# A change to a kernel

A Trainium2 kernel in Tile for eight cores. Each change is traced through the code before it is run; then its result is given, and at the end why.

## The inputs

From the reference program:

~~~python
kernel_name = 'mk_conv_preact_d1_conv_nhwc256_868303'
_drawn_inputs = setup_float32
def setup_float32(seed: int = 0):
    np.random.seed(seed)
    _w = jnp.asarray
    def _rec_inputs():
        import jax
        import jax.numpy as jnp
        _gk = jax.random.key(0)
        x = 7.22e-05 + 1 * jax.random.normal(jax.random.fold_in(_gk, 1), (32, 32, 32, 256), jnp.float32)
        return x
    x = _rec_inputs()
    def _L0_conv_setup():
        import jax, jax.numpy as jnp
        import numpy as np
        C = 256
        key = jax.random.key(0)
        ks = jax.random.split(key, 9)
        B, H, W = (32, 32, 32)
        s = C ** (-0.5)
        inputs = jax.random.normal(ks[0], (B, H, W, C), jnp.float32)
        Wq = jax.random.normal(ks[1], (C, C), jnp.float32) * s
        Wk = jax.random.normal(ks[2], (C, C), jnp.float32) * s
        Wv = jax.random.normal(ks[3], (C, C), jnp.float32) * s
        Wo = jax.random.normal(ks[4], (C, C), jnp.float32) * s
        bq = jnp.zeros((C,), jnp.float32)
        bk = jnp.zeros((C,), jnp.float32)
        bv = jnp.zeros((C,), jnp.float32)
        bo = jnp.zeros((C,), jnp.float32)
        return {'inputs': inputs, 'Wq': Wq, 'bq': bq, 'Wk': Wk, 'bk': bk, 'Wv': Wv, 'bv': bv, 'Wo': Wo, 'bo': bo}
    _L0_conv_all = _L0_conv_setup()
    _L0_conv_in = {k: v for k, v in _L0_conv_all.items() if k in ('Wq', 'bq', 'Wk', 'bk', 'Wv', 'bv', 'Wo', 'bo', )}
    del _L0_conv_all
    return {
        "x": x,
        "L0_conv_Wq": _L0_conv_in["Wq"],
        "L0_conv_bq": _L0_conv_in["bq"],
        "L0_conv_Wk": _L0_conv_in["Wk"],
        "L0_conv_bk": _L0_conv_in["bk"],
        "L0_conv_Wv": _L0_conv_in["Wv"],
        "L0_conv_bv": _L0_conv_in["bv"],
        "L0_conv_Wo": _L0_conv_in["Wo"],
        "L0_conv_bo": _L0_conv_in["bo"],
    }
def setup_float32(seed=0):
    import zlib
    import numpy as np
    out = dict(_drawn_inputs(seed))
    spreads = {'L0_conv_bq': (0.0, 0.8),
     'L0_conv_bk': (0.0, 0.8),
     'L0_conv_bv': (0.0, 0.1),
     'L0_conv_bo': (0.0, 0.1)}
    factors = {}
    for name, (base, spread) in spreads.items():
        noise = np.random.default_rng([zlib.crc32(name.encode()), seed]).standard_normal(out[name].shape)
        drawn = base * np.exp(spread * noise) if base else spread * noise
        out[name] = jnp.asarray(drawn.astype(out[name].dtype))
    for name, factor in factors.items():
        out[name] = (out[name] * factor).astype(out[name].dtype)
    return out
def setup_inputs():
    return {k: jnp.asarray(v).astype(jnp.bfloat16) for k, v in setup_float32(0).items()}
~~~

## The kernel

This version passes the check below.

~~~python
from contextlib import ExitStack
import concourse.bass as bass
import concourse.tile as tile
from concourse import mybir
from concourse.kernels.custom_comms import collective
from concourse.libnrt import (
    PhysicalAddress,
    get_dma_mask_from_physical,
    logical_to_physical_core_id,
)
F32 = mybir.dt.float32
BF16 = mybir.dt.bfloat16
ALU = mybir.AluOpType
ACT = mybir.ActivationFunctionType
ET = mybir.EngineType
N_CORES = 8
B = 4
C = 256
T = 1024
VW = 264
QT = 256
NU = B * T // QT
DEN_LO, DEN_HI = 1e-25, 1e25
def input_shard_spec():
    return {"x": (("core_a", "core_b", "hbm"), None, None, None)}
def _phys(arm, rank):
    base = arm.logical - arm.logical % 8
    return logical_to_physical_core_id(base + rank, arm.node_id_4 & 1, trn_type="TRN2")
def kernel(tc, ins, outs):
    nc = tc.nc
    x, out = ins["x"], outs[0]
    x_rows = x[:, :, :, :].rearrange("b h w c -> b (h w) c")
    x_d = x_rows.rearrange("b (j p) c -> b p j c", p=128)
    out_d = out[:, :, :, :].rearrange("b h w c -> b (h w) c").rearrange(
        "(r b) (q j p) c -> b q p r j c", b=B, p=128, j=2)
    with ExitStack() as es:
        const = es.enter_context(tc.sbuf_pool(name="const", bufs=1))
        big = es.enter_context(tc.sbuf_pool(name="big", bufs=1))
        work = es.enter_context(tc.sbuf_pool(name="work", bufs=2))
        ppool = es.enter_context(tc.sbuf_pool(name="ppool", bufs=3))
        small = es.enter_context(tc.sbuf_pool(name="small", bufs=4))
        ps_s = es.enter_context(tc.psum_pool(name="ps_s", bufs=2))
        ps_o = es.enter_context(tc.psum_pool(name="ps_o", bufs=2))
        ps_p = es.enter_context(tc.psum_pool(name="ps_p", bufs=2))
        xn = [big.tile([128, 8, C], BF16, name=f"xn{b}") for b in range(B)]
        xT = [big.tile([128, 2, T], BF16, name=f"xT{b}") for b in range(B)]
        wq = const.tile([128, 2, C], BF16, name="wq")
        wk = const.tile([128, 2, C], BF16, name="wk")
        wv = const.tile([128, 2, C], BF16, name="wv")
        wo = const.tile([128, 2, C], BF16, name="wo")
        rows = const.tile([1, 3, C], BF16, name="rows")
        for i in range(4):
            (nc.sync, nc.scalar)[i % 2].dma_start(out=xn[0][:, 2 * i:2 * i + 2, :],
                                                  in_=x_d[0][:, 2 * i:2 * i + 2, :])
        for t, nm, eng in ((wq, "L0_conv_Wq", nc.sync), (wk, "L0_conv_Wk", nc.scalar),
                           (wv, "L0_conv_Wv", nc.sync), (wo, "L0_conv_Wo", nc.scalar)):
            eng.dma_start(out=t[:], in_=ins[nm][:, :].rearrange("(k p) c -> p k c", p=128))
        for i, nm in enumerate(("L0_conv_bq", "L0_conv_bv", "L0_conv_bo")):
            nc.sync.dma_start(out=rows[:, i, :], in_=ins[nm][None, :])
        for b in range(1, B):
            nc.sync.dma_start_transpose(out=xT[b][:], in_=x_rows[b])
        for b in range(1, B):
            nc.sync.dma_start(out=xn[b][:], in_=x_d[b])
        warm = const.tile([128, 512], BF16, name="warm")
        nc.vector.memset(warm[:], 0.0)
        ident = const.tile([128, 128], BF16, name="ident")
        nc.gpsimd.memset(ident[:], 1.0)
        nc.gpsimd.affine_select(out=ident[:], in_=ident[:], pattern=[[-1, 128]], base=0,
                                channel_multiplier=1, compare_op=ALU.is_equal, fill=0.0)
        gmat = const.tile([128, 16, 8], F32, name="gmat")
        nc.gpsimd.memset(gmat[:], 1.0 / 8.0)
        nc.gpsimd.affine_select(out=gmat[:], in_=gmat[:], pattern=[[-8, 16], [0, 8]], base=0,
                                channel_multiplier=1, compare_op=ALU.is_ge, fill=0.0)
        nc.gpsimd.affine_select(out=gmat[:], in_=gmat[:], pattern=[[8, 16], [0, 8]], base=7,
                                channel_multiplier=-1, compare_op=ALU.is_ge, fill=0.0)
        ones = const.tile([128, 128], BF16, name="ones")
        nc.vector.memset(ones[:], 1.0)
        mhalf = const.tile([128, 2], F32, name="mhalf")
        nc.vector.memset(mhalf[:], -0.5)
        vt = [big.tile([128, 8, VW], BF16, name=f"vt{i}") for i in range(2)]
        for v in vt:
            nc.vector.memset(v[:, :, C:C + 1], 1.0)
        mm = const.tile([128, 2, C], BF16, name="mm")
        wp = const.tile([128, 2, C], BF16, name="wp")
        ucol = const.tile([128, 2], F32, name="ucol")
        bb = const.tile([128, C], F32, name="bb")
        wT = {}
        def w_transpose(nm, w, eng):
            t = const.tile([128, 2, C], BF16, name=f"w{nm}T")
            pt = ps_o.tile([128, 2, C], BF16, name="pt", tag="o")
            for e in range(2):
                for k in range(2):
                    nc.tensor.transpose(pt[:, e, k * 128:(k + 1) * 128],
                                        w[:, k, e * 128:(e + 1) * 128], ident[:])
            if eng is nc.scalar:
                eng.copy(out=t[:], in_=pt[:])
            else:
                eng.tensor_copy(out=t[:], in_=pt[:])
            wT[nm] = t
        def w_product(dst, lt, rt, eng):
            pm = ps_o.tile([128, 2, C], F32, name="pm", tag="o")
            for c in range(2):
                for e in range(2):
                    nc.tensor.matmul(pm[:, c, :], lhsT=lt[:, e, c * 128:(c + 1) * 128],
                                     rhs=rt[:, e, :], start=(e == 0), stop=(e == 1))
            if eng is nc.scalar:
                eng.copy(out=dst[:], in_=pm[:])
            else:
                eng.tensor_copy(out=dst[:], in_=pm[:])
        def u_col():
            pb = ps_o.tile([128, 2], F32, name="pb", tag="o")
            for e in range(2):
                nc.tensor.matmul(pb[:, e:e + 1], lhsT=rows[:, 0, e * 128:(e + 1) * 128],
                                 rhs=ones[0:1, 0:1], start=True, stop=True)
            bqc = const.tile([128, 2], BF16, name="bqc")
            nc.vector.tensor_copy(out=bqc[:], in_=pb[:])
            pu = ps_o.tile([128, 2], F32, name="pu", tag="o")
            for c in range(2):
                for e in range(2):
                    nc.tensor.matmul(pu[:, c:c + 1], lhsT=wT["k"][:, e, c * 128:(c + 1) * 128],
                                     rhs=bqc[:, e:e + 1], start=(e == 0), stop=(e == 1))
            nc.vector.tensor_copy(out=ucol[:], in_=pu[:])
        def b_row():
            pbv = ps_o.tile([128, 2, 128], F32, name="pbv", tag="o")
            for e in range(2):
                nc.tensor.matmul(pbv[:, e, :], lhsT=rows[:, 1, e * 128:(e + 1) * 128],
                                 rhs=ones[0:1, :], start=True, stop=True)
            bvs = const.tile([128, 2, 128], BF16, name="bvs")
            nc.vector.tensor_copy(out=bvs[:], in_=pbv[:])
            pbb = ps_o.tile([128, C], F32, name="pbb", tag="o")
            for e in range(2):
                nc.tensor.matmul(pbb[:], lhsT=bvs[:, e, :], rhs=wo[:, e, :], start=(e == 0), stop=False)
            nc.tensor.matmul(pbb[:], lhsT=ones[0:1, :], rhs=rows[:, 2, :], start=False, stop=True)
            nc.vector.tensor_copy(out=bb[:], in_=pbb[:])
        def group(mv, scale):
            pg = ps_o.tile([128, 2, 2], F32, name="pg", tag="o")
            nc.tensor.matmul(pg[:].rearrange("p a b -> p (a b)"),
                             lhsT=gmat[:].rearrange("p a b -> p (a b)"),
                             rhs=mv[:].rearrange("p a b -> p (a b)"), start=True, stop=True)
            g = small.tile([128, 2, 2], F32, name="g")
            nc.vector.tensor_scalar(g[:], pg[:], scale, None, ALU.mult)
            var = small.tile([128, 2], F32, name="var")
            nc.vector.tensor_tensor(var[:], g[:, :, 0], g[:, :, 0], ALU.mult)
            nc.vector.tensor_tensor(var[:], g[:, :, 1], var[:], ALU.subtract)
            nc.vector.tensor_scalar(var[:], var[:], 0.0, 1e-5, ALU.max, ALU.add)
            rstd = small.tile([128, 2], F32, name="rstd")
            nc.gpsimd.tensor_tensor(rstd[:], var[:], mhalf[:], ALU.pow)
            return g, rstd
        def norm_first():
            px = [ps_p.tile([128, T], BF16, name="px", tag="p") for _ in range(2)]
            gram = ps_s.tile([128, 2, 512], F32, name="gram", tag="ps")
            sums = ps_s.tile([128, 2, 512], F32, name="sums", tag="ps")
            for j in range(8):
                for k in range(2):
                    blk = xn[0][:, j, k * 128:(k + 1) * 128]
                    nc.tensor.matmul(gram[:, k, 0:128], lhsT=blk, rhs=blk, start=(j == 0), stop=(j == 7))
                    nc.tensor.matmul(sums[:, k, 0:1], lhsT=blk, rhs=ones[:, 0:1], start=(j == 0), stop=(j == 7))
                    nc.tensor.transpose(px[k][:, j * 128:(j + 1) * 128], blk, ident[:])
            mv = small.tile([128, 2, 2], F32, name="mv")
            junk = small.tile([128, 128], F32, name="junk")
            nc.vector.tensor_copy(out=mv[:, :, 0], in_=sums[:, :, 0])
            for k in range(2):
                nc.vector.scalar_tensor_tensor(junk[:], gram[:, k, 0:128], 1.0, ident[:], ALU.mult, ALU.mult,
                                               accum_out=mv[:, k, 1:2])
            g, rstd = group(mv, 1.0 / T)
            nmr = small.tile([128, 2], F32, name="nmr")
            nc.vector.scalar_tensor_tensor(nmr[:], g[:, :, 0], -1.0, rstd[:], ALU.mult, ALU.mult)
            for h in range(2):
                cols = slice(h * 512, (h + 1) * 512)
                nc.vector.tensor_scalar(xT[0][:, 0, cols], px[0][:, cols], g[:, 0, 0:1], rstd[:, 0:1],
                                        ALU.subtract, ALU.mult)
                nc.scalar.activation(out=xT[0][:, 1, cols], in_=px[1][:, cols], func=ACT.Identity,
                                     bias=nmr[:, 1:2], scale=rstd[:, 1:2])
        def norm(b):
            st = small.tile([128, 2, 2, 6], F32, name="st")
            mv = small.tile([128, 2, 2], F32, name="mv")
            for k in range(2):
                for h in range(2):
                    nc.vector.bn_stats(out=st[:, k, h, :], in_=xT[b][:, k, h * 512:(h + 1) * 512])
                nc.vector.bn_aggr(out=mv[:, k, :], in_=st[:, k, :, :].rearrange("p a b -> p (a b)"))
            sq = small.tile([128, 2], F32, name="sq")
            nc.vector.tensor_tensor(sq[:], mv[:, :, 0], mv[:, :, 0], ALU.mult)
            nc.vector.tensor_tensor(mv[:, :, 1], mv[:, :, 1], sq[:], ALU.add)
            g, rstd = group(mv, 1.0)
            for k in range(2):
                nc.vector.tensor_scalar(xT[b][:, k, :], xT[b][:, k, :], g[:, k, 0:1], rstd[:, k:k + 1],
                                        ALU.subtract, ALU.mult)
        tT = {}
        def proj_t(b, i):
            h, c = divmod(i, 2)
            if i == 0:
                tT[b] = work.tile([128, 2, T], BF16, name="tT")
            t = tT[b]
            cols = slice(h * 512, (h + 1) * 512)
            p = ps_p.tile([128, 512], F32, name="pt2", tag="p")
            for k in range(2):
                nc.tensor.matmul(p[:], lhsT=mm[:, k, c * 128:(c + 1) * 128],
                                 rhs=xT[b][:, k, cols], start=(k == 0), stop=(k == 1))
            if c:
                nc.scalar.activation(out=t[:, c, cols], in_=p[:], func=ACT.Identity, bias=ucol[:, c:c + 1])
            else:
                nc.vector.tensor_scalar(t[:, c, cols], p[:], ucol[:, c:c + 1], None, ALU.add)
        def proj_v(b, jj):
            v = vt[b % 2]
            p = ps_p.tile([128, 2, C], F32, name="pv", tag="p")
            for i in range(2):
                j = 2 * jj + i
                for k in range(2):
                    nc.tensor.matmul(p[:, i, :], lhsT=xT[b][:, k, j * 128:(j + 1) * 128],
                                     rhs=wp[:, k, :], start=(k == 0), stop=(k == 1))
            nc.vector.tensor_tensor(v[:, 2 * jj:2 * jj + 2, 0:C], p[:],
                                    bb[:].unsqueeze(1).broadcast_to([128, 2, C]), ALU.add)
        pT = {}
        def scores(u, mp):
            b, q = divmod(u, B)
            if mp == 0:
                pT[u] = ppool.tile([128, 8, QT], BF16, name="pT")
            p = ps_s.tile([128, 4, QT], F32, name="ps", tag="ps")
            for i in range(4):
                m = 4 * mp + i
                for k in range(2):
                    nc.tensor.matmul(p[:, i, :], lhsT=xT[b][:, k, m * 128:(m + 1) * 128],
                                     rhs=tT[b][:, k, q * QT:(q + 1) * QT],
                                     start=(k == 0), stop=(k == 1))
            nc.scalar.activation(out=pT[u][:, 4 * mp:4 * mp + 4, :], in_=p[:], func=ACT.Exp, scale=1.0 / 16.0)
        recv = [big.tile([128, 7, 2 * C], BF16, name=f"recv{u}") for u in range(NU)]
        y = [big.tile([128, 2, C], BF16, name=f"y{u}") for u in range(NU)]
        rinv = const.tile([128, 2 * NU], F32, name="rinv")
        def attend(u, i):
            b, q = divmod(u, B)
            p = ps_o.tile([128, C + 1], F32, name="po", tag="o")
            for m in range(8):
                nc.tensor.matmul(p[:], lhsT=pT[u][:, m, i * 128:(i + 1) * 128],
                                 rhs=vt[b % 2][:, m, 0:C + 1], start=(m == 0), stop=(m == 7))
            r = rinv[:, 2 * u + i:2 * u + i + 1]
            nc.vector.reciprocal(out=r, in_=p[:, C:C + 1])
            nc.vector.scalar_tensor_tensor(y[u][:, i, :], p[:, 0:C], r, xn[b][:, 2 * q + i, :],
                                           ALU.mult, ALU.add)
        flag = const.tile([128, 1], BF16, name="flag")
        flags = const.tile([128, N_CORES, 1], BF16, name="flags")
        unsafe = const.tile([1, 1], mybir.dt.int32, name="unsafe")
        def check_send():
            kept = const.tile([128, 2 * NU], F32, name="kept")
            same = const.tile([128, 2 * NU], F32, name="same")
            nc.vector.tensor_scalar(kept[:], rinv[:], 1.0 / DEN_HI, 1.0 / DEN_LO, ALU.max, ALU.min)
            with nc.allow_low_precision("counts up to 32"):
                nc.vector.scalar_tensor_tensor(same[:], kept[:], 1.0, rinv[:], ALU.mult, ALU.is_equal,
                                               accum_out=flag[:])
            cc = state["cc"]
            cc.remote_dma_broadcast_einops(flags[:], flag[:], remote_sem=cc.sems[2 * NU], repeat="R p f -> S p R f")
        def check_recv():
            cc = state["cc"]
            cc.wait_inc(cc.sems[2 * NU], 16, acquire=[flags[:]])
            pf = ps_o.tile([1, N_CORES], F32, name="pf", tag="o")
            nc.tensor.matmul(pf[:], lhsT=ones[:, 0:1], rhs=flags[:, :, 0], start=True, stop=True)
            count = small.tile([1, 1], F32, name="count")
            nc.vector.reduce_sum(out=count[:], in_=pf[:], axis=mybir.AxisListType.X)
            nc.vector.tensor_scalar(unsafe[:], count[:], float(N_CORES * 128 * 2 * NU), None, ALU.not_equal)
            return nc.values_load(unsafe[0:1, 0:1], min_val=0, max_val=1)
        y_all = nc.dram_tensor("y_all", [B * T, C], BF16)
        g_all = nc.dram_tensor("g_all", [N_CORES * B * T, C], BF16)
        def exact():
            for b in range(B):
                for i in range(4):
                    proj_t(b, i)
                for i in range(4):
                    proj_v(b, i)
                for n in range(8):
                    u, i = divmod(8 * b + n, 2)
                    p = ps_s.tile([128, 2, 512], F32, name="ps", tag="ps")
                    for h in range(2):
                        for k in range(2):
                            nc.tensor.matmul(p[:, h, :], lhsT=tT[b][:, k, n * 128:(n + 1) * 128],
                                             rhs=xT[b][:, k, h * 512:(h + 1) * 512],
                                             start=(k == 0), stop=(k == 1))
                    top = small.tile([128, 1], F32, name="top")
                    nc.vector.reduce_max(out=top[:], in_=p[:], axis=mybir.AxisListType.XY)
                    nc.vector.tensor_scalar(top[:], top[:], -1.0 / 16.0, None, ALU.mult)
                    pp = ppool.tile([128, 8, QT], BF16, name="pT")
                    nc.scalar.activation(out=pp[:, 0:4, :], in_=p[:].rearrange("p (a b) c -> p a (b c)", a=2)
                                         .rearrange("p a (b c) -> p (a b) c", c=QT),
                                         func=ACT.Exp, bias=top[:], scale=1.0 / 16.0)
                    row = pp[:].rearrange("p a b -> p (a b)")
                    pt = ps_p.tile([128, T], BF16, name="px", tag="p")
                    for m in range(8):
                        nc.tensor.transpose(pt[:, m * 128:(m + 1) * 128], row[:, m * 128:(m + 1) * 128], ident[:])
                    nc.vector.tensor_copy(out=row[:, T:2 * T], in_=pt[:])
                    po = ps_o.tile([128, C + 1], F32, name="po", tag="o")
                    for m in range(8):
                        nc.tensor.matmul(po[:], lhsT=row[:, T + m * 128:T + (m + 1) * 128],
                                         rhs=vt[b % 2][:, m, 0:C + 1], start=(m == 0), stop=(m == 7))
                    r = small.tile([128, 1], F32, name="r")
                    nc.vector.reciprocal(out=r[:], in_=po[:, C:C + 1])
                    nc.vector.scalar_tensor_tensor(y[u][:, i, :], po[:, 0:C], r[:], xn[b][:, n, :], ALU.mult, ALU.add)
                    nc.sync.dma_start(out=y_all[(8 * b + n) * 128:(8 * b + n + 1) * 128, :], in_=y[u][:, i, :])
            collective(tc, "AllGather", ALU.bypass, groups, [y_all[:, :]], [g_all[:, :]])
            nc.sync.dma_start(out=out[:, :, :, :].rearrange("b h w c -> (b h w) c"), in_=g_all[:, :])
        groups = [list(range(N_CORES))]
        near, far = range(1, 4), range(4, 8)
        state = {"stack": ExitStack()}
        def ship(u):
            if u == 0:
                state["cc"] = state["stack"].enter_context(tc.collective(
                    replica_groups=groups, shared_outs=[r[:] for r in recv] + [flags[:]], sems=2 * NU + 1))
            cc = state["cc"]
            b, q = divmod(u, B)
            for arm in tc.SwitchCoreId([ET.Pool, ET.SP], n=256):
                rank = arm.logical % 8
                if rank:
                    dst = _phys(arm, 0)
                    pa = PhysicalAddress.from_phys(dst, node_id=arm.node_id_4)
                    cc.remote_dma(recv[u][:, rank - 1, :], y[u][:].rearrange("p a b -> p (a b)"),
                                  remote_sem=cc.sems[2 * u + (rank in far)], pid=pa.pnc, routing_id=pa.rid,
                                  dma_engine_mask=get_dma_mask_from_physical(arm.pa.phys, dst))
                else:
                    if u == 0:
                        cc.wait_entry_barrier(synchronizes=[recv[u][:]])
                    nc.sync.dma_start(out=out_d[b, q][:, 0], in_=y[u][:])
                    for s, ranks in enumerate((near, far)):
                        total = sum(bin(get_dma_mask_from_physical(_phys(arm, r), arm.pa.phys)).count("1")
                                    for r in ranks)
                        cc.wait_inc(cc.sems[2 * u + s], total,
                                    acquire=[recv[u][:, ranks[0] - 1:ranks[-1], :]])
                        for r in ranks:
                            nc.sync.dma_start(out=out_d[b, q][:, r],
                                              in_=recv[u][:, r - 1, :].rearrange("p (j c) -> p j c", c=C))
        with tc.manual_schedule(engines={ET.PE}):
            pw = ps_o.tile([128, 512], F32, name="pw", tag="o")
            for i in range(8):
                nc.tensor.matmul(pw[:], lhsT=warm[:, 0:128], rhs=warm[:], start=True, stop=True)
            norm_first()
            w_transpose("q", wq, nc.scalar)
            w_transpose("k", wk, nc.vector)
            w_product(mm, wT["q"], wT["k"], nc.vector)
            u_col()
            w_transpose("v", wv, nc.scalar)
            w_product(wp, wT["v"], wo, nc.scalar)
            b_row()
            for i in range(4):
                proj_t(0, i)
            scores(0, 0)
            scores(0, 1)
            for i in range(4):
                proj_v(0, i)
            for u in range(NU):
                b, q = divmod(u, B)
                nxt = b + 1 < B
                if q == 0 and nxt:
                    norm(b + 1)
                for i in range(2):
                    if u + 1 < NU:
                        scores(u + 1, i)
                    if nxt and q in (1, 2):
                        for e in (2 * i, 2 * i + 1):
                            (proj_t if q == 1 else proj_v)(b + 1, e)
                    attend(u, i)
                if u == NU - 1:
                    check_send()
                ship(u)
            bad = check_recv()
        state["stack"].close()
        with tc.If(bad != 0):
            exact()
~~~

## The check

Each version is built for the chip and then run in the instruction-level simulator with its race detector on. The run must end, and the outputs must be finite and agree with the reference within bounds. A version can fail by a data race, a semaphore race, a deadlock, NaN or inf, wrong values, a read of memory that it has not written, or a refusal by the build. The simulator fills memory that was never written with NaN and refuses most reads of bytes that still belong to an earlier tile. Tile gives a tile its slot at its first write; tiles of one tag take their slots in the order in which the code first writes them, while other ready work may be reordered; a deadlock over slots is found when the kernel is built.

## Change 1, to the kernel above

~~~diff
--- before.py
+++ after.py
@@ -21,6 +21,7 @@
 QT = 256
 NU = B * T // QT
 DEN_LO, DEN_HI = 1e-25, 1e25
+PIECES = [(b, j, 4) for b in range(B) for j in (0, 4)][:-1] + [(B - 1, 4, 2), (B - 1, 6, 1), (B - 1, 7, 1)]
 def input_shard_spec():
     return {"x": (("core_a", "core_b", "hbm"), None, None, None)}
 def _phys(arm, rank):
@@ -32,7 +33,7 @@
     x_rows = x[:, :, :, :].rearrange("b h w c -> b (h w) c")
     x_d = x_rows.rearrange("b (j p) c -> b p j c", p=128)
     out_d = out[:, :, :, :].rearrange("b h w c -> b (h w) c").rearrange(
-        "(r b) (q j p) c -> b q p r j c", b=B, p=128, j=2)
+        "(r b) (j p) c -> b p r j c", b=B, p=128)
     with ExitStack() as es:
         const = es.enter_context(tc.sbuf_pool(name="const", bufs=1))
         big = es.enter_context(tc.sbuf_pool(name="big", bufs=1))
@@ -48,19 +49,22 @@
         wk = const.tile([128, 2, C], BF16, name="wk")
         wv = const.tile([128, 2, C], BF16, name="wv")
         wo = const.tile([128, 2, C], BF16, name="wo")
-        rows = const.tile([1, 3, C], BF16, name="rows")
+        bqc = const.tile([128, 2], BF16, name="bqc")
+        bvc = const.tile([128, 2], BF16, name="bvc")
+        bor = const.tile([1, C], BF16, name="bor")
         for i in range(4):
-            (nc.sync, nc.scalar)[i % 2].dma_start(out=xn[0][:, 2 * i:2 * i + 2, :],
-                                                  in_=x_d[0][:, 2 * i:2 * i + 2, :])
-        for t, nm, eng in ((wq, "L0_conv_Wq", nc.sync), (wk, "L0_conv_Wk", nc.scalar),
-                           (wv, "L0_conv_Wv", nc.sync), (wo, "L0_conv_Wo", nc.scalar)):
-            eng.dma_start(out=t[:], in_=ins[nm][:, :].rearrange("(k p) c -> p k c", p=128))
-        for i, nm in enumerate(("L0_conv_bq", "L0_conv_bv", "L0_conv_bo")):
-            nc.sync.dma_start(out=rows[:, i, :], in_=ins[nm][None, :])
+            nc.sync.dma_start(out=xn[0][:, 2 * i:2 * i + 2, :], in_=x_d[0][:, 2 * i:2 * i + 2, :])
+        for t, nm in ((wq, "L0_conv_Wq"), (wk, "L0_conv_Wk"), (wv, "L0_conv_Wv"), (wo, "L0_conv_Wo")):
+            nc.sync.dma_start(out=t[:], in_=ins[nm][:, :].rearrange("(k p) c -> p k c", p=128))
+        with nc.allow_non_contiguous_dma(reason="256 bias values, one per partition"):
+            nc.scalar.dma_start(out=bqc[:], in_=ins["L0_conv_bq"][:].rearrange("(e p) -> p e", p=128))
+            nc.scalar.dma_start(out=bvc[:], in_=ins["L0_conv_bv"][:].rearrange("(e p) -> p e", p=128))
+        nc.scalar.dma_start(out=bor[:], in_=ins["L0_conv_bo"][None, :])
         for b in range(1, B):
             nc.sync.dma_start_transpose(out=xT[b][:], in_=x_rows[b])
         for b in range(1, B):
             nc.sync.dma_start(out=xn[b][:], in_=x_d[b])
+        es.enter_context(tc.manual_schedule(engines={ET.PE, ET.DVE, ET.Activation, ET.Pool}))
         warm = const.tile([128, 512], BF16, name="warm")
         nc.vector.memset(warm[:], 0.0)
         ident = const.tile([128, 128], BF16, name="ident")
@@ -73,6 +77,8 @@
                                 channel_multiplier=1, compare_op=ALU.is_ge, fill=0.0)
         nc.gpsimd.affine_select(out=gmat[:], in_=gmat[:], pattern=[[8, 16], [0, 8]], base=7,
                                 channel_multiplier=-1, compare_op=ALU.is_ge, fill=0.0)
+        gmat0 = const.tile([128, 16, 8], F32, name="gmat0")
+        nc.gpsimd.tensor_scalar(gmat0[:], gmat[:], 1.0 / T, None, ALU.mult)
         ones = const.tile([128, 128], BF16, name="ones")
         nc.vector.memset(ones[:], 1.0)
         mhalf = const.tile([128, 2], F32, name="mhalf")
@@ -84,7 +90,10 @@
         wp = const.tile([128, 2, C], BF16, name="wp")
         ucol = const.tile([128, 2], F32, name="ucol")
         bb = const.tile([128, C], F32, name="bb")
+        bvs = const.tile([128, 2, 128], BF16, name="bvs")
         wT = {}
+        def evac(eng, out, in_):
+            (nc.scalar.copy if eng is nc.scalar else eng.tensor_copy)(out=out, in_=in_)
         def w_transpose(nm, w, eng):
             t = const.tile([128, 2, C], BF16, name=f"w{nm}T")
             pt = ps_o.tile([128, 2, C], BF16, name="pt", tag="o")
@@ -92,28 +101,16 @@
                 for k in range(2):
                     nc.tensor.transpose(pt[:, e, k * 128:(k + 1) * 128],
                                         w[:, k, e * 128:(e + 1) * 128], ident[:])
-            if eng is nc.scalar:
-                eng.copy(out=t[:], in_=pt[:])
-            else:
-                eng.tensor_copy(out=t[:], in_=pt[:])
+            evac(eng, t[:], pt[:])
             wT[nm] = t
-        def w_product(dst, lt, rt, eng):
-            pm = ps_o.tile([128, 2, C], F32, name="pm", tag="o")
+        def w_product(dst, lt, rt, engs):
             for c in range(2):
+                pm = ps_o.tile([128, C], F32, name="pm", tag="o")
                 for e in range(2):
-                    nc.tensor.matmul(pm[:, c, :], lhsT=lt[:, e, c * 128:(c + 1) * 128],
+                    nc.tensor.matmul(pm[:], lhsT=lt[:, e, c * 128:(c + 1) * 128],
                                      rhs=rt[:, e, :], start=(e == 0), stop=(e == 1))
-            if eng is nc.scalar:
-                eng.copy(out=dst[:], in_=pm[:])
-            else:
-                eng.tensor_copy(out=dst[:], in_=pm[:])
+                evac(engs[c], dst[:, c, :], pm[:])
         def u_col():
-            pb = ps_o.tile([128, 2], F32, name="pb", tag="o")
-            for e in range(2):
-                nc.tensor.matmul(pb[:, e:e + 1], lhsT=rows[:, 0, e * 128:(e + 1) * 128],
-                                 rhs=ones[0:1, 0:1], start=True, stop=True)
-            bqc = const.tile([128, 2], BF16, name="bqc")
-            nc.vector.tensor_copy(out=bqc[:], in_=pb[:])
             pu = ps_o.tile([128, 2], F32, name="pu", tag="o")
             for c in range(2):
                 for e in range(2):
@@ -121,85 +118,60 @@
                                      rhs=bqc[:, e:e + 1], start=(e == 0), stop=(e == 1))
             nc.vector.tensor_copy(out=ucol[:], in_=pu[:])
         def b_row():
-            pbv = ps_o.tile([128, 2, 128], F32, name="pbv", tag="o")
-            for e in range(2):
-                nc.tensor.matmul(pbv[:, e, :], lhsT=rows[:, 1, e * 128:(e + 1) * 128],
-                                 rhs=ones[0:1, :], start=True, stop=True)
-            bvs = const.tile([128, 2, 128], BF16, name="bvs")
-            nc.vector.tensor_copy(out=bvs[:], in_=pbv[:])
             pbb = ps_o.tile([128, C], F32, name="pbb", tag="o")
             for e in range(2):
                 nc.tensor.matmul(pbb[:], lhsT=bvs[:, e, :], rhs=wo[:, e, :], start=(e == 0), stop=False)
-            nc.tensor.matmul(pbb[:], lhsT=ones[0:1, :], rhs=rows[:, 2, :], start=False, stop=True)
+            nc.tensor.matmul(pbb[:], lhsT=ones[0:1, :], rhs=bor[:], start=False, stop=True)
             nc.vector.tensor_copy(out=bb[:], in_=pbb[:])
-        def group(mv, scale):
-            pg = ps_o.tile([128, 2, 2], F32, name="pg", tag="o")
-            nc.tensor.matmul(pg[:].rearrange("p a b -> p (a b)"),
-                             lhsT=gmat[:].rearrange("p a b -> p (a b)"),
+        def group(pg, mv, mat):
+            nc.tensor.matmul(pg.rearrange("p a b -> p (a b)"), lhsT=mat[:].rearrange("p a b -> p (a b)"),
                              rhs=mv[:].rearrange("p a b -> p (a b)"), start=True, stop=True)
             g = small.tile([128, 2, 2], F32, name="g")
-            nc.vector.tensor_scalar(g[:], pg[:], scale, None, ALU.mult)
+            nc.vector.tensor_copy(out=g[:], in_=pg)
+            msq = small.tile([128, 2], F32, name="msq")
+            nc.vector.tensor_tensor(msq[:], g[:, :, 0], g[:, :, 0], ALU.mult)
             var = small.tile([128, 2], F32, name="var")
-            nc.vector.tensor_tensor(var[:], g[:, :, 0], g[:, :, 0], ALU.mult)
-            nc.vector.tensor_tensor(var[:], g[:, :, 1], var[:], ALU.subtract)
-            nc.vector.tensor_scalar(var[:], var[:], 0.0, 1e-5, ALU.max, ALU.add)
+            for k in range(2):
+                nc.vector.tensor_scalar(var[:, k:k + 1], g[:, k, 1:2], msq[:, k:k + 1], 0.0, ALU.subtract, ALU.max)
             rstd = small.tile([128, 2], F32, name="rstd")
-            nc.gpsimd.tensor_tensor(rstd[:], var[:], mhalf[:], ALU.pow)
+            nc.gpsimd.tensor_scalar(rstd[:], var[:], 1e-5, -0.5, ALU.add, ALU.pow)
             return g, rstd
-        def norm_first():
-            px = [ps_p.tile([128, T], BF16, name="px", tag="p") for _ in range(2)]
-            gram = ps_s.tile([128, 2, 512], F32, name="gram", tag="ps")
-            sums = ps_s.tile([128, 2, 512], F32, name="sums", tag="ps")
-            for j in range(8):
-                for k in range(2):
-                    blk = xn[0][:, j, k * 128:(k + 1) * 128]
-                    nc.tensor.matmul(gram[:, k, 0:128], lhsT=blk, rhs=blk, start=(j == 0), stop=(j == 7))
-                    nc.tensor.matmul(sums[:, k, 0:1], lhsT=blk, rhs=ones[:, 0:1], start=(j == 0), stop=(j == 7))
-                    nc.tensor.transpose(px[k][:, j * 128:(j + 1) * 128], blk, ident[:])
-            mv = small.tile([128, 2, 2], F32, name="mv")
-            junk = small.tile([128, 128], F32, name="junk")
-            nc.vector.tensor_copy(out=mv[:, :, 0], in_=sums[:, :, 0])
-            for k in range(2):
-                nc.vector.scalar_tensor_tensor(junk[:], gram[:, k, 0:128], 1.0, ident[:], ALU.mult, ALU.mult,
-                                               accum_out=mv[:, k, 1:2])
-            g, rstd = group(mv, 1.0 / T)
-            nmr = small.tile([128, 2], F32, name="nmr")
-            nc.vector.scalar_tensor_tensor(nmr[:], g[:, :, 0], -1.0, rstd[:], ALU.mult, ALU.mult)
+        def normalise(b, g, rstd, cols, k):
+            nc.vector.tensor_scalar(xT[b][:, k, cols], xT[b][:, k, cols], g[:, k, 0:1], rstd[:, k:k + 1],
+                                    ALU.subtract, ALU.mult)
+        halves = [slice(0, 512), slice(512, 1024)]
+        stats = {}
+        def norm_stats(b, k):
+            if k == 0:
+                stats[b] = small.tile([128, 2, 2, 6], F32, name="st"), small.tile([128, 2, 2], F32, name="mv")
+            st, mv = stats[b]
             for h in range(2):
-                cols = slice(h * 512, (h + 1) * 512)
-                nc.vector.tensor_scalar(xT[0][:, 0, cols], px[0][:, cols], g[:, 0, 0:1], rstd[:, 0:1],
-                                        ALU.subtract, ALU.mult)
-                nc.scalar.activation(out=xT[0][:, 1, cols], in_=px[1][:, cols], func=ACT.Identity,
-                                     bias=nmr[:, 1:2], scale=rstd[:, 1:2])
-        def norm(b):
-            st = small.tile([128, 2, 2, 6], F32, name="st")
-            mv = small.tile([128, 2, 2], F32, name="mv")
-            for k in range(2):
-                for h in range(2):
-                    nc.vector.bn_stats(out=st[:, k, h, :], in_=xT[b][:, k, h * 512:(h + 1) * 512])
-                nc.vector.bn_aggr(out=mv[:, k, :], in_=st[:, k, :, :].rearrange("p a b -> p (a b)"))
-            sq = small.tile([128, 2], F32, name="sq")
-            nc.vector.tensor_tensor(sq[:], mv[:, :, 0], mv[:, :, 0], ALU.mult)
-            nc.vector.tensor_tensor(mv[:, :, 1], mv[:, :, 1], sq[:], ALU.add)
-            g, rstd = group(mv, 1.0)
-            for k in range(2):
-                nc.vector.tensor_scalar(xT[b][:, k, :], xT[b][:, k, :], g[:, k, 0:1], rstd[:, k:k + 1],
-                                        ALU.subtract, ALU.mult)
+                nc.vector.bn_stats(out=st[:, k, h, :], in_=xT[b][:, k, halves[h]])
+            nc.vector.bn_aggr(out=mv[:, k, :], in_=st[:, k, :, :].rearrange("p a b -> p (a b)"))
+            if k:
+                sq = small.tile([128, 2], F32, name="sq")
+                nc.vector.tensor_tensor(sq[:], mv[:, :, 0], mv[:, :, 0], ALU.mult)
+                nc.vector.tensor_tensor(mv[:, :, 1], mv[:, :, 1], sq[:], ALU.add)
+        def norm_apply(b):
+            pg = ps_p.tile([128, 2, 2], F32, name="pg", tag="p")
+            g, rstd = group(pg[:], stats[b][1], gmat)
+            for k in range(2):
+                normalise(b, g, rstd, slice(0, T), k)
         tT = {}
         def proj_t(b, i):
             h, c = divmod(i, 2)
             if i == 0:
                 tT[b] = work.tile([128, 2, T], BF16, name="tT")
             t = tT[b]
-            cols = slice(h * 512, (h + 1) * 512)
+            cols = halves[h]
             p = ps_p.tile([128, 512], F32, name="pt2", tag="p")
             for k in range(2):
                 nc.tensor.matmul(p[:], lhsT=mm[:, k, c * 128:(c + 1) * 128],
                                  rhs=xT[b][:, k, cols], start=(k == 0), stop=(k == 1))
-            if c:
+            if c and b == 0:
+                nc.vector.tensor_scalar(t[:, c, cols], p[:], ucol[:, c:c + 1], None, ALU.add)
+            else:
                 nc.scalar.activation(out=t[:, c, cols], in_=p[:], func=ACT.Identity, bias=ucol[:, c:c + 1])
-            else:
-                nc.vector.tensor_scalar(t[:, c, cols], p[:], ucol[:, c:c + 1], None, ALU.add)
         def proj_v(b, jj):
             v = vt[b % 2]
             p = ps_p.tile([128, 2, C], F32, name="pv", tag="p")
@@ -223,8 +195,9 @@
                                      rhs=tT[b][:, k, q * QT:(q + 1) * QT],
                                      start=(k == 0), stop=(k == 1))
             nc.scalar.activation(out=pT[u][:, 4 * mp:4 * mp + 4, :], in_=p[:], func=ACT.Exp, scale=1.0 / 16.0)
-        recv = [big.tile([128, 7, 2 * C], BF16, name=f"recv{u}") for u in range(NU)]
-        y = [big.tile([128, 2, C], BF16, name=f"y{u}") for u in range(NU)]
+        recv = [big.tile([128, 7, nj, C], BF16, name=f"recv{i}") for i, (_, _, nj) in enumerate(PIECES)]
+        y = [big.tile([128, nj, C], BF16, name=f"y{i}") for i, (_, _, nj) in enumerate(PIECES)]
+        y_at = {8 * b + j + d: (i, d) for i, (b, j, nj) in enumerate(PIECES) for d in range(nj)}
         rinv = const.tile([128, 2 * NU], F32, name="rinv")
         def attend(u, i):
             b, q = divmod(u, B)
@@ -232,10 +205,16 @@
             for m in range(8):
                 nc.tensor.matmul(p[:], lhsT=pT[u][:, m, i * 128:(i + 1) * 128],
                                  rhs=vt[b % 2][:, m, 0:C + 1], start=(m == 0), stop=(m == 7))
-            r = rinv[:, 2 * u + i:2 * u + i + 1]
+            n = 2 * u + i
+            piece, d = y_at[n]
+            r = rinv[:, n:n + 1]
             nc.vector.reciprocal(out=r, in_=p[:, C:C + 1])
-            nc.vector.scalar_tensor_tensor(y[u][:, i, :], p[:, 0:C], r, xn[b][:, 2 * q + i, :],
+            nc.vector.scalar_tensor_tensor(y[piece][:, d, :], p[:, 0:C], r, xn[b][:, 2 * q + i, :],
                                            ALU.mult, ALU.add)
+            if n == 2 * NU - 1:
+                check_send()
+            if (piece, d) == (piece, PIECES[piece][2] - 1):
+                ship(piece)
         flag = const.tile([128, 1], BF16, name="flag")
         flags = const.tile([128, N_CORES, 1], BF16, name="flags")
         unsafe = const.tile([1, 1], mybir.dt.int32, name="unsafe")
@@ -247,10 +226,10 @@
                 nc.vector.scalar_tensor_tensor(same[:], kept[:], 1.0, rinv[:], ALU.mult, ALU.is_equal,
                                                accum_out=flag[:])
             cc = state["cc"]
-            cc.remote_dma_broadcast_einops(flags[:], flag[:], remote_sem=cc.sems[2 * NU], repeat="R p f -> S p R f")
+            cc.remote_dma_broadcast_einops(flags[:], flag[:], remote_sem=cc.sems[-1], repeat="R p f -> S p R f")
         def check_recv():
             cc = state["cc"]
-            cc.wait_inc(cc.sems[2 * NU], 16, acquire=[flags[:]])
+            cc.wait_inc(cc.sems[-1], 16, acquire=[flags[:]])
             pf = ps_o.tile([1, N_CORES], F32, name="pf", tag="o")
             nc.tensor.matmul(pf[:], lhsT=ones[:, 0:1], rhs=flags[:, :, 0], start=True, stop=True)
             count = small.tile([1, 1], F32, name="count")
@@ -266,7 +245,7 @@
                 for i in range(4):
                     proj_v(b, i)
                 for n in range(8):
-                    u, i = divmod(8 * b + n, 2)
+                    piece, d = y_at[8 * b + n]
                     p = ps_s.tile([128, 2, 512], F32, name="ps", tag="ps")
                     for h in range(2):
                         for k in range(2):
@@ -291,73 +270,97 @@
                                          rhs=vt[b % 2][:, m, 0:C + 1], start=(m == 0), stop=(m == 7))
                     r = small.tile([128, 1], F32, name="r")
                     nc.vector.reciprocal(out=r[:], in_=po[:, C:C + 1])
-                    nc.vector.scalar_tensor_tensor(y[u][:, i, :], po[:, 0:C], r[:], xn[b][:, n, :], ALU.mult, ALU.add)
-                    nc.sync.dma_start(out=y_all[(8 * b + n) * 128:(8 * b + n + 1) * 128, :], in_=y[u][:, i, :])
+                    nc.vector.scalar_tensor_tensor(y[piece][:, d, :], po[:, 0:C], r[:], xn[b][:, n, :], ALU.mult, ALU.add)
+                    nc.sync.dma_start(out=y_all[(8 * b + n) * 128:(8 * b + n + 1) * 128, :], in_=y[piece][:, d, :])
             collective(tc, "AllGather", ALU.bypass, groups, [y_all[:, :]], [g_all[:, :]])
             nc.sync.dma_start(out=out[:, :, :, :].rearrange("b h w c -> (b h w) c"), in_=g_all[:, :])
         groups = [list(range(N_CORES))]
         near, far = range(1, 4), range(4, 8)
         state = {"stack": ExitStack()}
-        def ship(u):
-            if u == 0:
+        def ship(i):
+            if i == 0:
                 state["cc"] = state["stack"].enter_context(tc.collective(
-                    replica_groups=groups, shared_outs=[r[:] for r in recv] + [flags[:]], sems=2 * NU + 1))
+                    replica_groups=groups, shared_outs=[r[:] for r in recv] + [flags[:]],
+                    sems=2 * len(PIECES) + 1))
             cc = state["cc"]
-            b, q = divmod(u, B)
+            b, j, nj = PIECES[i]
             for arm in tc.SwitchCoreId([ET.Pool, ET.SP], n=256):
                 rank = arm.logical % 8
                 if rank:
                     dst = _phys(arm, 0)
                     pa = PhysicalAddress.from_phys(dst, node_id=arm.node_id_4)
-                    cc.remote_dma(recv[u][:, rank - 1, :], y[u][:].rearrange("p a b -> p (a b)"),
-                                  remote_sem=cc.sems[2 * u + (rank in far)], pid=pa.pnc, routing_id=pa.rid,
+                    cc.remote_dma(recv[i][:, rank - 1, :, :].rearrange("p a b -> p (a b)"),
+                                  y[i][:].rearrange("p a b -> p (a b)"),
+                                  remote_sem=cc.sems[2 * i + (rank in far)], pid=pa.pnc, routing_id=pa.rid,
                                   dma_engine_mask=get_dma_mask_from_physical(arm.pa.phys, dst))
                 else:
-                    if u == 0:
-                        cc.wait_entry_barrier(synchronizes=[recv[u][:]])
-                    nc.sync.dma_start(out=out_d[b, q][:, 0], in_=y[u][:])
+                    if i == 0:
+                        cc.wait_entry_barrier(synchronizes=[recv[i][:]])
+                    nc.sync.dma_start(out=out_d[b][:, 0, j:j + nj, :], in_=y[i][:])
                     for s, ranks in enumerate((near, far)):
                         total = sum(bin(get_dma_mask_from_physical(_phys(arm, r), arm.pa.phys)).count("1")
                                     for r in ranks)
-                        cc.wait_inc(cc.sems[2 * u + s], total,
-                                    acquire=[recv[u][:, ranks[0] - 1:ranks[-1], :]])
-                        for r in ranks:
-                            nc.sync.dma_start(out=out_d[b, q][:, r],
-                                              in_=recv[u][:, r - 1, :].rearrange("p (j c) -> p j c", c=C))
-        with tc.manual_schedule(engines={ET.PE}):
-            pw = ps_o.tile([128, 512], F32, name="pw", tag="o")
-            for i in range(8):
-                nc.tensor.matmul(pw[:], lhsT=warm[:, 0:128], rhs=warm[:], start=True, stop=True)
-            norm_first()
-            w_transpose("q", wq, nc.scalar)
-            w_transpose("k", wk, nc.vector)
-            w_product(mm, wT["q"], wT["k"], nc.vector)
-            u_col()
-            w_transpose("v", wv, nc.scalar)
-            w_product(wp, wT["v"], wo, nc.scalar)
-            b_row()
-            for i in range(4):
-                proj_t(0, i)
-            scores(0, 0)
-            scores(0, 1)
-            for i in range(4):
-                proj_v(0, i)
-            for u in range(NU):
-                b, q = divmod(u, B)
-                nxt = b + 1 < B
-                if q == 0 and nxt:
-                    norm(b + 1)
-                for i in range(2):
-                    if u + 1 < NU:
-                        scores(u + 1, i)
-                    if nxt and q in (1, 2):
-                        for e in (2 * i, 2 * i + 1):
-                            (proj_t if q == 1 else proj_v)(b + 1, e)
-                    attend(u, i)
-                if u == NU - 1:
-                    check_send()
-                ship(u)
-            bad = check_recv()
+                        part = recv[i][:, ranks[0] - 1:ranks[-1], :, :]
+                        cc.wait_inc(cc.sems[2 * i + s], total, acquire=[part])
+                        nc.sync.dma_start(out=out_d[b][:, ranks[0]:ranks[-1] + 1, j:j + nj, :], in_=part)
+        pw = ps_o.tile([128, 512], F32, name="pw", tag="o")
+        for i in range(6):
+            nc.tensor.matmul(pw[:], lhsT=warm[:, 0:128], rhs=warm[:], start=True, stop=True)
+        px = [ps_p.tile([128, T], BF16, name="px", tag="p") for _ in range(2)]
+        gram = ps_s.tile([128, 2, 512], F32, name="gram", tag="ps")
+        sums = ps_s.tile([128, 2, 512], F32, name="sums", tag="ps")
+        for j in range(8):
+            for k in range(2):
+                blk = xn[0][:, j, k * 128:(k + 1) * 128]
+                nc.tensor.matmul(gram[:, k, 0:128], lhsT=blk, rhs=blk, start=(j == 0), stop=(j == 7))
+                nc.tensor.matmul(sums[:, k, 0:1], lhsT=blk, rhs=ones[:, 0:1], start=(j == 0), stop=(j == 7))
+                nc.tensor.transpose(px[k][:, j * 128:(j + 1) * 128], blk, ident[:])
+            if j == 3:
+                for k in range(2):
+                    nc.vector.tensor_copy(out=xT[0][:, k, halves[0]], in_=px[k][:, halves[0]])
+        mv = small.tile([128, 2, 2], F32, name="mv0")
+        junk = small.tile([128, 128], F32, name="junk")
+        nc.vector.tensor_copy(out=mv[:, :, 0], in_=sums[:, :, 0])
+        for k in range(2):
+            nc.vector.scalar_tensor_tensor(junk[:], gram[:, k, 0:128], 1.0, ident[:], ALU.mult, ALU.mult,
+                                           accum_out=mv[:, k, 1:2])
+        w_transpose("q", wq, nc.scalar)
+        w_transpose("k", wk, nc.scalar)
+        g, rstd = group(sums[:, 0, 8:12].rearrange("p (a b) -> p a b", a=2), mv, gmat0)
+        for k in range(2):
+            evac(nc.scalar, xT[0][:, k, halves[1]], px[k][:, halves[1]])
+        w_product(mm, wT["q"], wT["k"], (nc.scalar, nc.vector))
+        for h in range(2):
+            for k in range(2):
+                normalise(0, g, rstd, halves[h], k)
+        nc.gpsimd.tensor_copy(out=bvs[:], in_=bvc[:].unsqueeze(2).broadcast_to([128, 2, 128]))
+        u_col()
+        w_transpose("v", wv, nc.scalar)
+        proj_t(0, 0)
+        proj_t(0, 1)
+        w_product(wp, wT["v"], wo, (nc.scalar, nc.vector))
+        proj_t(0, 2)
+        proj_t(0, 3)
+        b_row()
+        scores(0, 0)
+        scores(0, 1)
+        for i in range(4):
+            proj_v(0, i)
+        for u in range(NU):
+            b, q = divmod(u, B)
+            nxt = b + 1 < B
+            for i in range(2):
+                if u + 1 < NU:
+                    scores(u + 1, i)
+                if nxt and q == 1 and i == 0:
+                    norm_apply(b + 1)
+                if nxt and q >= 2:
+                    for e in (2 * i, 2 * i + 1):
+                        (proj_t if q == 2 else proj_v)(b + 1, e)
+                attend(u, i)
+                if nxt and q == 0:
+                    norm_stats(b + 1, i)
+        bad = check_recv()
         state["stack"].close()
         with tc.If(bad != 0):
             exact()
~~~

### Trace

1. The diff, in order.
   - `PIECES` is new. `out_d` loses its `q` axis and becomes `b p r j c`.
   - `rows` becomes `bqc`, `bvc` and `bor`. The first loads all move to SP, and the biases load on ACT.
   - `manual_schedule` now covers PE, DVE, Activation and Pool, up to the end of `es`.
   - `gmat0` and `evac` are new, and `bvs` moves out of `b_row`. `w_product` uses one `[128, C]` PSUM tile per `c`.
   - `u_col` and `b_row` lose their bias transposition.
   - `group` takes a PSUM view and a matrix, and `rstd` uses one Pool `tensor_scalar`.
   - `norm_first` is inlined: `px` goes raw into `xT[0]` and is normalised in place. `norm` splits into `norm_stats` and `norm_apply`.
   - `proj_t` changes its evacuating engines. `recv`, `y` and the semaphores go by piece, and `attend` calls `check_send` and `ship`.
   - Rank 0 stores each near or far group with one DMA. The main loop is reordered.

2. Pieces. The comprehension gives 8 entries, the slice keeps 7, and three are appended, so there are 10. Their `nj` sum is 7·4+2+1+1 = 32. `y_at` maps n=0 to (0,0), n=3 to (0,3), n=28 and 29 to piece 7, n=30 to (8,0) and n=31 to (9,0). `ship(0)` runs at n=3 and creates `cc`. The last piece ships at n=31 after `check_send`, so `cc` exists there. `sems=21` gives indices 0 to 19 for pieces and 20 for `sems[-1]`. Each index has one purpose.

3. Output indices. For near, `part` is `recv[i][:, 0:3]` and the destination is ranks 1:4. For far, they are 3:7 and 4:8. Both shapes are `[128, 3 or 4, nj, 256]`. Row (r·4+b), position (j·128+p) agrees with the old (q·2+j). Is a four-dim DRAM pattern a problem? With `nj=4` the destination does not merge r with j, while the source does. The Trainium skill's SBUF page describes a four-dim tensor layout for engine operands. It does not say a limit below four for this DMA. The partition stays at dim 0 on the SBUF side, so the addresses are right; only an unseen builder limit remains.

4. SBUF. `recv` is 7·32·512 = 114688 bytes before and after, and `y` is 16384 both times. `rows` frees 1536; `bor` adds 512, `gmat0` 512 and `bvc` 4. The small pool gains `msq` and `mv0` and loses `nmr`. The total shrinks against the old layout, even with small tiles padded modestly, so space closes.

5. Biases. `bqc[p,e]` is bq[e·128+p], the value `pb` used to hold. `bvs` copies `bvc` over 128 columns on Pool, SBUF to SBUF, before `b_row` reads it. `bor` is a one-partition row against `ones[0:1, :]`. All three are written under their new names before the first read, and the two-byte bias runs sit under `allow_non_contiguous_dma`.

6. PSUM at the start. `px[k]` is 1024 bf16, one bank. After j=3, DVE reads `px[k][:, halves[0]]` while PE goes on to write columns 512 and up of that same bank. Can these collide? The PSUM page says two engines on one bank and quadrant collide even at disjoint columns. Both accesses go through one tile, and Tile orders same-bank pairs of different engines within a tensor; `manual_schedule` fixes the order on an engine and the old code relied on generated waits under it too. PE's j=4 transposes therefore wait for the DVE copies. DVE has only memsets ahead of them, so there is no cycle.

7. `sums[:, 0, 8:12]` as the target of `group`. Its start=True clears written bits of that bank, but accumulation ended at j=7. `mv` is read from column 0 by DVE and is also `rhs`, so the matmul comes after that read. Columns 8 to 11 are written, then copied to `g`. `gram` and `sums` have separate banks per k, so no open group loses its bits.

8. Statistics. `gmat0` is 1/8·1/1024 on the mask, so `g` holds the mean and E[x²] over 8 channels. `var` is (g1−msq) max 0; the 1e-5 and the power −0.5 follow on Pool, all in SBUF. Value for value this equals the old chain. The raw copy of bf16 `px` into bf16 `xT[0]` is exact, and normalising in place has the same shape as the old `norm`. `halves[1]` is written by ACT and then read by DVE; Tile sees both under `xT[0]`.

9. Slots under fixed order on four engines. A deadlock can arise where a tile's first write has to wait for a reader written later.
   - Tag "o": pw, pt, pt, pm, pm, pu, pt, pm, pm, pbb, po. Each read is written before the tile two places on, and pw has no reader.
   - Tag "p": both `px` finish with the ACT evacuation, before `proj_t(0,0)`.
   - Tag "ps": `gram` and `sums` finish at `g`, before `scores(0,0)`.
   - `tT` for b+1 takes the slot of b−1, whose last `scores` came earlier. `g`, `msq`, `var` and `rstd` are taken four times over four buffers.
   
   No backward wait appears.

10. Main loop, b=0. At u=0, `norm_stats(1,0)` and `(1,1)` run. At u=1, `norm_apply(1)` runs with both mv halves present. At u=2, `proj_t(1,0..3)` runs. At u=3, `scores(4,·)` reads a complete `tT[1]`, and `proj_v(1,·)` fills `vt[1]` while `attend(3)` reads `vt[0]`. At u=4, `attend` reads all of `vt[1]`. For b=1, `vt[0]` is refilled at u=7, after `attend(3)`. At b=3 `nxt` is false, so nothing is missed.

11. Pool order with the arms. Could rank 0, held in an arm, block something its peers need? `rstd` for batch 1 is at u=1, i=0, and `ship(0)` follows at i=1. The other ranks' pieces do not depend on rank 0's later compute once the entry barrier has been signalled. Rank 0 sends its flag before waiting for piece 9. At worst there is delay, not a cycle.

12. Semaphores. Each `sems[2*i+s]` receives one DMA from each rank of its group, and `total` sums the same masks. The wait takes the full total before the merged store reads `part`. The remote source `y[i]` is flattened to `nj*256`, matching the destination. `exact` writes the same rows through `y_at`.

13. Weighing. No certain fault was met. The riskiest new access is the DVE read of half a `px` bank during the transposes, closed by the same-tile bank ordering behind `px[k][:, halves[0]]`. The remaining doubts are builder refusals: the four-dim store, or `tc.If` under the wider `manual_schedule`. The printed lines establish neither. The forecast is a pass.

Verdict before the run: it passes the check (chance of passing: 77 in 100).

### Result

The version was refused by the build.

~~~text
AssertionError: tensor_scalar on nc.gpsimd: op0=add and op1=pow must each be one of bypass, add, subtract, mult, max, min, is_equal, is_gt, is_ge, is_le, is_lt, the Pool engine's TENSOR_SCALAR op set (neuron-cc: NCC_IXCG966 "Instruction engine check failed (Pool)"; a bit-vector op pair is a Vector-engine-only form there, NCC_IBIR766). not_equal and the bit-vector ops run on nc.vector.tensor_scalar; divide, pow, mod and abs_max on neither engine's tensor_scalar
~~~

## Trying a fix

The message refuses a `tensor_scalar` on `nc.gpsimd` whose op0 is add and op1 is pow. Pow is outside the Pool op set that it lists. The one line with that pair is `nc.gpsimd.tensor_scalar(rstd[:], var[:], 1e-5, -0.5, ALU.add, ALU.pow)` in `group`. The change wrote it in place of a Pool `tensor_tensor` with `ALU.pow` against `mhalf`, and the passing version built with that form. Both the batch 0 call and `norm_apply` go through this line. A repair has to supply (var + 1e-5) to the power -0.5. The message says that pow runs on neither engine's `tensor_scalar`, so moving the line to DVE cannot help. The add can stay on Pool alone, and the power returns to `tensor_tensor` with the still initialised `mhalf`. The only other Pool `tensor_scalar`, for `gmat0`, uses `ALU.mult`, which is in the list.

~~~diff
--- before.py
+++ after.py
@@ -135,5 +135,6 @@
                 nc.vector.tensor_scalar(var[:, k:k + 1], g[:, k, 1:2], msq[:, k:k + 1], 0.0, ALU.subtract, ALU.max)
             rstd = small.tile([128, 2], F32, name="rstd")
-            nc.gpsimd.tensor_scalar(rstd[:], var[:], 1e-5, -0.5, ALU.add, ALU.pow)
+            nc.gpsimd.tensor_scalar(var[:], var[:], 1e-5, None, ALU.add)
+            nc.gpsimd.tensor_tensor(rstd[:], var[:], mhalf[:], ALU.pow)
             return g, rstd
         def normalise(b, g, rstd, cols, k):
~~~

Add is in the printed set, and the pow form is the one that passed before. Both Pool instructions keep the same partitions, no tile is added, and Tile orders the in-place write of `var` before its read. The arithmetic is unchanged. What remains is a fault the refusal may have hidden: the merged four-dim store into `out_d`, or the collective and `tc.If` under the wider manual schedule. That keeps the chance moderate. Chance of passing: 66 in 100.

The patched version was refused by the build.

~~~text
ValueError: Unable to balance aps with more than 3 dims for APs out and recv0_176 with shapes [128, 3, 4, 256] and [128, 12, 1, 256]; aps [[256, 128], [1048576, 3], [32768, 4], [1, 256]] and [[7168, 128], [256, 12], [1, 1], [1, 256]]
Generated at kernel.py:306
ant_traceback:   File "test.py", line 546, in test_kernel
_ret = kernel(tc, ins, outs)
File "kernel.py", line 361, in kernel
attend(u, i)
File "kernel.py", line 218, in attend
ship(piece)
File "kernel.py", line 306, in ship
nc.sync.dma_start(out=out_d[b][:, ranks[0]:ranks[-1] + 1, j:j + nj, :], in_=part)
[cut]
~~~

### A second try, on top of the first

The first cause held: the Pool refusal is gone, and a second fault that it hid now shows. The message cannot balance `out` with `recv0_176`, the near store of piece 0. On `out` the aps are [1048576, 3] over ranks, [32768, 4] over row blocks and [1, 256] over channels, beside 128 partitions. Since 4 blocks of 32768 make 131072, not 1048576, the two middle dims cannot merge. The source merges them as [256, 12], yet the pair still needs four dims against a limit of 3. The change's one store per group set this off, for far ranks and for `nj=2` too. A repair has to drop ranks or blocks from each store. One store per block, `part[:, :, d, :]`, keeps the group's ranks together as the change wanted, after the same wait.

~~~diff
--- before.py
+++ after.py
@@ -304,5 +304,7 @@
                         part = recv[i][:, ranks[0] - 1:ranks[-1], :, :]
                         cc.wait_inc(cc.sems[2 * i + s], total, acquire=[part])
-                        nc.sync.dma_start(out=out_d[b][:, ranks[0]:ranks[-1] + 1, j:j + nj, :], in_=part)
+                        for d in range(nj):
+                            nc.sync.dma_start(out=out_d[b][:, ranks[0]:ranks[-1] + 1, j + d, :],
+                                              in_=part[:, :, d, :])
         pw = ps_o.tile([128, 512], F32, name="pw", tag="o")
         for i in range(6):
~~~

Each store now pairs [128, 3 or 4, 256] on both sides, three dims, and `d` covers all 32 blocks over the pieces. Each reads a part of the acquired region, so the wait still orders it. Rank 0's own store already has three dims. The build stopped at the store in `ship(0)`, so later pieces, the closing of the collective and `tc.If` under the wider `manual_schedule` have not been run and are the main risk. Chance of passing: 72 in 100.

The patched version passed the check.

The passing run confirms both repairs together for the check; the first try's run had already shown the Pool refusal gone. The patch cures both faults, though the patched version was not run on a chip. It gives up the single store per group: pieces of four blocks now take four stores per group, and piece 7 takes two. One store per rank, as before the change, was another place to mend.

## Why change 1 failed

Two build rules decide the case, and both come from the messages: an engine's `tensor_scalar` takes only its listed ops, and a DMA's two access patterns must balance within three dims. Before the change, the exponent lay in `mhalf` for a `tensor_tensor`, and each rank had its own store. The build refuses each line for its ops or its access patterns, so neither values nor schedule matter.

On a chip. The build refuses this version, so no program exists and nothing reaches a chip.

The trace in hindsight. Step 8 passed over the first faulty line. It checked the arithmetic and the memory in "the 1e-5 and the power −0.5 follow on Pool, all in SBUF", but not whether Pool accepts the op in the new form. Step 1 had noted the single `tensor_scalar`, and no step tested it. The code held a warning: the diff removed the only reader of `mhalf` and left `nc.vector.memset(mhalf[:], -0.5)`. The exact op list appears only in the message.

Step 3 came close to the second fault. It saw that "With `nj=4` the destination does not merge r with j, while the source does", which is the condition that the second run refused. It then took reassurance from a layout for engine operands, which is not evidence for a DMA, and left "only an unseen builder limit". The old stores never needed a fourth dim, so nothing printed showed that one would build.

Step 13's "No certain fault was met" and its forecast rest on these two gaps, since both calls were certain to be refused. It did name the four-dim store among its doubts. Its other doubt, `tc.If` under the wider `manual_schedule`, did not come true: the patched version keeps that schedule and passes.

To carry over. When a change moves an op to another instruction form, check the op against that form's set on that engine; when it merges several DMAs into one, count the dims left after merging on both sides, since here pow was refused in `tensor_scalar` and a fourth dim in the merged store.
